# A change to a kernel

A Trainium2 kernel in raw Bass. Each change is traced through the code before it is run; then its result is given, and at the end why.

## The inputs

From the reference program:

~~~python
kernel_name = 'mk_perceiver_d2_seqx_r4_b8f390'
~~~

The reference program's inputs, by name, type and shape:

~~~text
x: float32 [16, 64, 256]
ctx_1024: float32 [16, 1601, 256]
mask_BxS_ik1: int32 [16, 64]
L0_xattn_Wq: float32 [256, 256]
L0_xattn_bq: float32 [256]
L0_xattn_Wk: float32 [256, 256]
L0_xattn_bk: float32 [256]
L0_xattn_Wv: float32 [256, 256]
L0_xattn_bv: float32 [256]
L0_xattn_Wfc: float32 [256, 256]
L0_xattn_bfc: float32 [256]
L0_attn_W_DQ: float32 [128, 16]
L0_attn_W_UQ: float32 [16, 128]
L0_attn_W_DKV: float32 [256, 16]
L0_attn_W_UKV: float32 [32, 256]
L0_attn_W_QR: float32 [64, 16]
L0_attn_W_KR: float32 [64, 16]
L0_attn_W_O: float32 [16, 16]
L0_attn_q_norm_w: float32 [16]
L0_attn_k_norm_w: float32 [16]
L0_ffn_tile_sigs: float32 [8, 32]
L0_ffn_W: float32 [8, 256, 256]
L0_ffn_b: float32 [8, 256]
L1_xattn_Wq: float32 [256, 256]
L1_xattn_bq: float32 [256]
L1_xattn_Wk: float32 [256, 256]
L1_xattn_bk: float32 [256]
L1_xattn_Wv: float32 [256, 256]
L1_xattn_bv: float32 [256]
L1_attn_W_in: float32 [2056, 256]
L1_attn_conv_w: float32 [512, 1, 4]
L1_attn_conv_b: float32 [512]
L1_attn_A_log: float32 [8, 64]
L1_attn_D: float32 [8]
L1_attn_dt_bias: float32 [8]
L1_attn_W_out: float32 [256, 512]
L1_ffn_gate_w: float32 [64, 256]
L1_ffn_gate_bias: float32 [64]
L1_ffn_We_gate: float32 [64, 256, 128]
L1_ffn_We_up: float32 [64, 256, 128]
L1_ffn_We_down: float32 [64, 128, 256]
L1_ffn_Ws_gate: float32 [256, 128]
L1_ffn_Ws_up: float32 [256, 128]
L1_ffn_Ws_down: float32 [128, 256]
~~~

## The kernel

This version passes the check below. Parts that the changes do not touch are left out, as marked.

~~~python
import math
from contextlib import ExitStack
import numpy as np
import concourse.bass as bass
from concourse import mybir
F32 = mybir.dt.float32
I32 = mybir.dt.int32
BF16 = mybir.dt.bfloat16
ALU = mybir.AluOpType
ACT = mybir.ActivationFunctionType
AX = mybir.AxisListType.X
ds = bass.ds
P = 128
B, S, D = 16, 64, 256
T = B * S
NT = T // P
DH = D // P
NK = 1601
KC = NK // P
# ... lines 20 to 27 left out
E, FE = 64, 128
# ... lines 29 to 36 left out
def wait(eng, sem, value):
    if isinstance(value, int) and value <= 0:
        return
    eng.wait_ge(sem, value)
def perceiver(nc, a, out):
    with ExitStack() as ctx:
        def sb(name, shape, dt=F32, own=ctx, side="left"):
            return own.enter_context(nc.sbuf_tensor(name, shape, dt, side=side))
        def sem(name, own=ctx):
            return own.enter_context(nc.semaphore(name))
        ps = ctx.enter_context(nc.psum_tensor("ps", [P, 8, 512], F32))
# ... lines 48 to 50 left out
        ident = sb("ident", [P, P])
# ... lines 52 to 56 left out
        xn_rows = nc.dram_tensor("xn_rows", (T, D), F32).ap()
        ffn_rows = nc.dram_tensor("ffn_rows_dram", (T, D), F32).ap()
        y_rows = nc.dram_tensor("y_rows", (P * P + T * 8, D), F32).ap()
# ... lines 60 to 123 left out
        def issue(eng, loads):
            for dst, src, s in loads:
                eng.dma_start(dst, src).then_inc(s, 16)
        def joined_weights(l, w, r, banks, st, side):
            wq, wk, bq, bk = (w[k] for k in ("wq", "wk", "bq", "bk"))
            b_turn, b_joined, b_small = banks
            class joined:
# ... lines 131 to 161 left out
                def act_queries(act):
                    act.wait_ge(s_wt, 2 * r + 1)
                    nc.scalar.copy(joined.turned[:].rearrange("p h d -> p (h d)"), ps[:, b_turn, :]).then_inc(s_wf, 1)
                    act.wait_ge(s_wp, 4 * r + 1)
                    nc.scalar.copy(joined.small[:, D + 1:D + 3], ps[:, b_small, D + 1:D + 3])
                    nc.scalar.copy(wq[:].rearrange("p h d -> p (h d)"), ps[:, b_joined, :]).then_inc(s_wc, 1)
                def act_constants(act):
                    act.wait_ge(s_wp, 4 * r + 2)
                    nc.scalar.copy(joined.small[:, 0:D + 1], ps[:, b_small, 0:D + 1]).then_inc(s_wc, 1)
# ... lines 171 to 197 left out
        def load_columns(eng, q, u, ctxT, s):
            eng.dma_start(ctxT[:, u, :, :, :].rearrange("p b h k -> p (b h) k"),
                          a["ctx_T"][ds(q * 4, 4), :, :].rearrange("x p k -> p x k")).then_inc(s[u], 16)
        def load_rows(eng, q, u, ctxN, s):
# ... lines 202 to 204 left out
            eng.dma_start(ctxN[0:KR, u, :, KC, :],
                          a["ctx_1024"][ds(q * 2, 2), KC * P:NK, :].rearrange("b p d -> p b d")).then_inc(s[u], 16)
# ... lines 207 to 233 left out
        def cross_attention(l, weights, masked, bufs, sync_first, sync_second, prep=None, arrive=None):
# ... lines 235 to 253 left out
            first, second, third = (0, 2), (2, 4), (4, 8)
# ... lines 255 to 263 left out
            def vec_queries(dve, tiles, place, counts):
                t0, t1 = tiles
                for e in range(DH):
# ... lines 267 to 269 left out
                    src = ps[:, bank, col:col + (t1 - t0) * P].rearrange("p (j t) -> p j t", j=t1 - t0)
# ... lines 271 to 289 left out
            with nc.Block(no_gpsimd_drain=True) as block:
# ... lines 291 to 301 left out
                def pe_transposes(pe, p, u):
                    pe.wait_ge(s_ex, (p + p0) + 1)
                    for g, (c0, c1) in enumerate(groups):
# ... lines 305 to 308 left out
                        for c in range(c0, c1):
                            k = P if c < KC else KR
                            src = prob[:, u, c:KC * P:KC] if c < KC else prob[:, u, KC * P:NK]
# ... lines 312 to 326 left out
                def pe_ut(pe, p, u):
                    pe.wait_ge(s_un, (p + p0) + 1)
                    wait(pe, s_uc, (p + p0))
                    for h in range(DH):
                        mm = pe.transpose(ps[:, 7, h * P:(h + 1) * P], un[:, u, h * P:(h + 1) * P], ident[:])
# ... lines 332 to 346 left out
                def _(pe):
# ... lines 348 to 354 left out
                    pe_queries(pe, first, place_first)
# ... lines 356 to 362 left out
                    pe_queries(pe, second, place_second, False)
                    pe.wait_ge(s_q2, 6 * r + 4)
                    pe_transposes(pe, 0, 0)
                    def step(p, u, q, qb):
                        pe_scores(pe, p, u, q)
                        if isinstance(p, int) and p == 1:
# ... lines 369 to 372 left out
                        if masked and isinstance(p, int) and p == 2:
                            pe_join_values(pe)
                        pe_pv(pe, p - 1, 1 - u, qb)
                        if isinstance(p, int) and p == 1:
                            pe.wait_ge(s_q2, 6 * r + 6)
                        pe_transposes(pe, p, u)
                        if masked and isinstance(p, int) and p == 2:
                            pe.wait_ge(s_wc, 3)
                        pe_ut(pe, p - 1, 1 - u)
                        if masked and isinstance(p, int) and p == 1:
                            pe.wait_ge(w["loaded2"], w["loads2"])
                            joined.pe_turn(pe, wv, 6)
                        if not (isinstance(p, int) and p < 2):
                            pe_out(pe, p - 2, u)
                    step(1, 1, 0, 0)
                    step(2, 0, 1, 0)
                    with pe.Fori(1, NT // 2 - 1) as i:
                        step(i * 2 + 1, 1, i, i)
                        step(i * 2 + 2, 0, i + 1, i)
                    step(NT - 1, 1, NT // 2 - 1, NT // 2 - 1)
# ... lines 393 to 408 left out
                def vec_max(dve, p, u):
# ... lines 410 to 412 left out
                    nc.vector.scalar_tensor_tensor(en[:, u:u + 1], mx[:, u:u + 1], 1.0 / 16, rowc[:, ds(p, 1)], ALU.mult, ALU.add)
                    dve.drain()
                    nc.vector.tensor_tensor(nb[:, u:u + 1], rowc[:, ds(p, 1)], en[:, u:u + 1], ALU.subtract).then_inc(s_mx, 1)
                def copy_group(eng, op, p, u, g, s):
                    c0, c1 = groups[g]
                    eng.wait_ge(s_pt, 4 * (p + p0) + g + 1)
                    if not (isinstance(p, int) and p < 2):
# ... lines 420 to 423 left out
                def vec_norm(dve, p, u):
                    dve.wait_ge(s_pv, (p + p0) + 1)
                    if not (isinstance(p, int) and p < 2):
# ... lines 427 to 430 left out
                def vec_residual(dve, p):
                    dve.wait_ge(s_omm, p + p0 + 1)
                    nc.vector.tensor_tensor(xt[:, ds(p, 1), :], xt[:, ds(p, 1), :], ps[:, 6:7, D:2 * D], ALU.add).then_inc(s_res, 1)
# ... lines 434 to 450 left out
                def _(dve):
# ... lines 452 to 473 left out
                    vec_queries(dve, first, place_first, (1, 2))
                    norm_moments(dve, plan, 1, 5)
                    vec_constants(dve, *first)
                    norm_apply(dve, plan, 1)
                    vec_max(dve, 0, 0)
                    vec_queries(dve, second, place_second, (3, 3))
# ... lines 480 to 482 left out
                    def step(p, u):
                        if masked and isinstance(p, int) and p == 2:
# ... lines 485 to 487 left out
                        if isinstance(p, int) and p == 1:
# ... lines 489 to 492 left out
                        if isinstance(p, int) and p == 2:
                            dve.wait_ge(s_bias, NT * r + NT)
                        if not (isinstance(p, int) and p < 2):
                            vec_residual(dve, p - 2)
                    step(1, 1)
                    step(2, 0)
                    with dve.Fori(1, NT // 2 - 1) as i:
                        step(i * 2 + 1, 1)
                        step(i * 2 + 2, 0)
                    if prep:
                        prep.constants(dve)
                    step(NT - 1, 1)
# ... lines 505 to 515 left out
                def act_exp(act, p, u):
                    act.wait_ge(s_mx, (p + p0) + 1)
                    if not (isinstance(p, int) and p < 2):
# ... lines 519 to 522 left out
                def act_ut(act, p, u):
                    act.wait_ge(s_ut, p + p0 + 1)
                    nc.scalar.copy(UT[:, u, :, :], ps[:, 7, 0:D].rearrange("p (h t) -> p h t", h=DH)).then_inc(s_uc, 1)
                @block.scalar
                def _(act):
# ... lines 528 to 534 left out
                    copy_group(act, nc.scalar.copy, 0, 0, 0, s_pca)
                    copy_group(act, nc.scalar.copy, 0, 0, 2, s_pca)
                    norm_copies(act, plan, 4, NT, late_place)
                    def step(p, u):
                        act_exp(act, p, u)
                        if masked and isinstance(p, int) and p == 2:
                            act.wait_ge(s_wp, 4)
                            nc.scalar.copy(wv[:].rearrange("p h d -> p (h d)"), ps[:, 7, :]).then_inc(s_wc, 1)
                        copy_group(act, nc.scalar.copy, p, u, 0, s_pca)
                        copy_group(act, nc.scalar.copy, p, u, 2, s_pca)
                        act_ut(act, p - 1, 1 - u)
                    step(1, 1)
                    if masked:
                        act.wait_ge(s_wt, 2)
                        nc.scalar.copy(turned[:].rearrange("p h d -> p (h d)"), ps[:, 6, :]).then_inc(s_wf, 1)
                    step(2, 0)
                    with act.Fori(1, NT // 2 - 1) as i:
                        step(i * 2 + 1, 1)
                        step(i * 2 + 2, 0)
                    step(NT - 1, 1)
# ... lines 555 to 560 left out
                def _(pool):
                    def load_q(p, u):
                        if not (isinstance(p, int) and p < 2):
                            pool.wait_ge(s_sc, (p + p0) - 1)
                        nc.gpsimd.tensor_copy(qcur[:, u, :, :], Q2[:, ds(p, 1), :, :].rearrange("p o h t -> p (o h) t")).then_inc(s_qc, 1)
# ... lines 566 to 586 left out
                def _(sp):
                    def step(p, u, last=False):
# ... lines 589 to 591 left out
                        if not (isinstance(p, int) and p < 1):
# ... lines 593 to 595 left out
                    step(0, 0)
                    step(1, 1)
                    sync_second(sp)
                    with sp.Fori(1, NT // 2 - 1) as i:
                        step(i * 2, 0)
                        step(i * 2 + 1, 1)
                    step(NT - 2, 0, True)
# ... lines 603 to 616 left out
        def latent_preparation(w, st, sem):
# ... lines 618 to 640 left out
            class prep:
# ... lines 642 to 652 left out
                choice = own("choice", [1, 8], I32)
                myrank = own("myrank", [NTILE, 1])
                def composites(pe):
# ... lines 656 to 666 left out
                    pe.transpose(ps[:, 4, 3 * P:4 * P], hpad[:].rearrange("p x n -> p (x n)"), ident[:])
# ... lines 668 to 675 left out
                def keep_scores(act):
                    act.wait_ge(s_rs, 1)
                    nc.scalar.copy(order[:].rearrange("p t s -> p (t s)"), ps[:, 7, :])
                def constants(dve):
# ... lines 680 to 686 left out
                    nc.vector.tensor_reduce(fourths[:], ident[:].rearrange("p (x n) -> p x n", n=8), AX, ALU.add)
                    nc.vector.tensor_tensor(prep.hmask[:], c_head[:, 0:4], c_head[:, 4:8], ALU.add)
                    nc.vector.tensor_copy(prep.identb[:], ident[:])
# ... lines 690 to 692 left out
                    for i, x in enumerate((w["qn"], w["kn"])):
                        nc.vector.tensor_tensor(wpick[:, i, :, :], ident[:].rearrange("p (x d) -> p x d", d=16), bc(x[:], 1, 8), ALU.mult)
# ... lines 695 to 698 left out
                    nc.vector.tensor_tensor(ranks[:], ident[0:NTILE, 0:NTILE], rank[0:NTILE, :], ALU.mult)
# ... lines 700 to 730 left out
        def latent_and_ffn(w, prep, x1, sem):
# ... lines 732 to 742 left out
            def latent_attention():
# ... lines 744 to 927 left out
                with nc.Block(no_gpsimd_drain=True) as block:
# ... lines 929 to 938 left out
                    def _(pe):
# ... lines 940 to 951 left out
                        def turn(j):
                            u = j % 2
                            pe.wait_ge(s_ex, j + 1)
                            for g in range(2):
                                wait(pe, s_pc, 2 * j + g - 1)
                                for i in range(4):
                                    mm = pe.transpose(ps[:, 4 + g, i * P:(i + 1) * P],
                                                      sm[:, u, g, i // 2, 2 * (i % 2):2 * (i % 2) + 2, :].rearrange("p h k -> p (h k)"), ident[:])
# ... lines 960 to 1013 left out
                    def _(act):
                        for j in range(NT):
# ... lines 1016 to 1021 left out
                            for g in range(2):
                                act.wait_ge(s_pt, 2 * j + g + 1)
                                nc.scalar.copy(pT[:, u, 4 * g:4 * g + 4, :],
# ... lines 1025 to 1027 left out
            def routed_ffn(first, second, joined):
                st = ExitStack()
                RING = 3
# ... lines 1031 to 1045 left out
                with nc.Block(no_gpsimd_drain=True) as block:
                    def digits_of(eng, u):
                        return eng.value_load(choice[0:1, u // 2:u // 2 + 1], min_val=0, max_val=8 ** 8 - 1)
                    def place(eng, op, u, digits, which, s):
                        wait(eng, s_mm, u - RING + 1)
                        for g in which:
                            t = (digits >> (3 * (4 * (u % 2) + g))) & 7
                            op(wp[:, u % RING, g, :, :], wf[:, ds(t * DH, DH), :]).then_inc(s, 1)
# ... lines 1054 to 1059 left out
                    def _(sp):
                        first(sp)
# ... lines 1062 to 1066 left out
                        second(sp)
# ... lines 1068 to 1093 left out
                    def _(act):
# ... lines 1095 to 1102 left out
                        for u in range(16):
                            if u % 2 == 0:
                                digits = digits_of(act, u)
                            place(act, nc.scalar.copy, u, digits, by_act(u), s_wa)
                            if u in (4, 8):
                                take(act, nc.scalar.copy, u // 2 - 2, s_yo[0])
                            if u == 10:
                                move(0)
                        take(act, nc.scalar.copy, 4, s_yo[0])
                        take(act, nc.scalar.copy, 6, s_yo[0])
# ... lines 1113 to 1138 left out
            ctx_x1, w_x1, first, second = x1()
            arrive = routed_ffn(first, second, w_x1["joined"])
# ... lines 1141 to 1151 left out
        def state_space(w, w_moe, sync_first):
# ... lines 1153 to 1176 left out
            chosen = c_lvl[:].bitcast(I32)
# ... lines 1178 to 1231 left out
            with nc.Block(no_gpsimd_drain=True) as block:
# ... lines 1233 to 1265 left out
                def _(pe):
# ... lines 1267 to 1293 left out
                    def turn(j):
# ... lines 1295 to 1298 left out
                        for c in range(CI):
                            mm = pe.transpose(ps[:, 4 + j % 4, c * P:(c + 1) * P], xc[:, c, j * P:(j + 1) * P], ident[:])
# ... lines 1301 to 1359 left out
                    def out(j, first, last):
                        for c in range(first, last):
# ... lines 1362 to 1364 left out
                    def turn_normalised(p):
                        pe.wait_ge(s_xn, lr * NT + p + 1)
                        wait(pe, s_cp, lr * NT + p - 1 if p >= 2 else 0)
                        for x in range(2):
                            for h in range(DH):
                                mm = pe.transpose(ps[:, turn_banks[p], (2 * x + h) * P:(2 * x + h + 1) * P], xn[:, 2 * p + x, h * P:(h + 1) * P], ident[:])
# ... lines 1371 to 1402 left out
                def _(act):
# ... lines 1404 to 1409 left out
                    def evict(i):
                        act.wait_ge(s_pm, i + 1)
                        src = ps[:, 2 * slot[i]:2 * slot[i] + 2, :].rearrange("p a n -> p (a n)")
                        m = columns[i]
                        c = m % CI
                        if m < CI:
                            nc.scalar.copy(xi[:, c, :, 3:S + 3], src.rearrange("p (b s) -> p b s", s=S)).then_inc(s_ev, 1)
                        elif m < 2 * CI:
                            nc.scalar.activation(sz[:, c, :], src, ACT.Silu).then_inc(s_ev, 1)
                        else:
                            nc.scalar.copy((bT if m < 3 * CI else cT)[:, c, :], src).then_inc(s_ev, 1)
# ... lines 1421 to 1424 left out
                    def decay_quarter(c, q):
                        dst = dec[:, c % 2, 2 * q:2 * q + 2, :, :].rearrange("p j l t -> p (j l t)")
                        if c == 1:
                            act.wait_ge(s_ld[1][q // 2], 32)
                            src = dst
                        else:
                            act.wait_ge(s_lq[q], 32 * (c - 1))
                            act.wait_ge(s_g, (c - 1) * NT // 2)
                            src = stage[c][q].rearrange("p j l t -> p (j l t)")
                        nc.scalar.activation(dst, src, ACT.Exp, scale=aneg[:, c:c + 1]).then_inc(s_e, 1)
                    def begin(g):
                        act.wait_ge(s_g, g + 1)
                        wait(act, s_y, g - 1)
                        nc.scalar.copy(gm[:, g % 2, :, :], two_pairs(g)[:, :, WHOLE:PC]).then_inc(s_gi, 1)
# ... lines 1439 to 1444 left out
                    for c in range(CI):
                        act.wait_ge(s_cv, c + 1)
                        nc.scalar.activation(xc[:, c, :], xc[:, c, :], ACT.Silu).then_inc(s_cs, 1)
# ... lines 1448 to 1455 left out
                    for p in range(NT // 2):
                        act.wait_ge(s_tr, lr * NT + p + 1)
                        nc.scalar.copy(xnT[:, :, 2 * p * P:2 * (p + 1) * P].rearrange("p h (x t) -> p x h t", x=2),
# ... lines 1459 to 1462 left out
                def factors(eng, e, c, h, side, src, s, levels=range(LV)):
                    eng.wait_ge(s_e, exps_for(c, h))
                    for l in levels:
                        w = 32 >> l
                        f = dec[:, c % 2, 4 * h:4 * h + 4, l, :].rearrange("p j (k r w) -> p j k r w", r=2, w=w)[:, :, :, side, :]
                        g = src[:, c, 4 * h * P:(4 * h + 4) * P].rearrange("p (j k r w) -> p j k r w", j=4, r=2, w=w)[:, :, :, side, :]
# ... lines 1469 to 1485 left out
                def _(dve):
# ... lines 1487 to 1520 left out
                    def convolve(c):
# ... lines 1522 to 1524 left out
                        for k in range(3):
                            dve.drain()
                            last = nc.vector.scalar_tensor_tensor(acc, xi[:, c, :, k:k + S], cw[:, 4 * c + k:4 * c + k + 1], acc,
# ... lines 1528 to 1625 left out
        def experts(w):
# ... lines 1627 to 1650 left out
            sloti = own("sloti", [P, 3, NT, 8], I32)
# ... lines 1652 to 1659 left out
            codei = own("codei", [P, P], I32)
            codef = own("codef", [P, P])
            home = own("home", [P, P])
            idxt = own("idxt", [P, P], I32)
            rowt = own("rowt", [P, P], I32)
# ... lines 1665 to 1669 left out
            first = own("first", [P, E])
# ... lines 1671 to 1677 left out
            counti = own("counti", [P, 2], I32)
            count = own("count", [P, 2])
            by_ring = own("by_ring", [P, 2])
            etab = own("etab", [1, 3, P], I32)
            RING = 8
            LEAST, MOST = 4, 12
            LEAST2, MOST2 = 1, E // 16
            trip = own("trip", [1, 2], I32)
            hs = own("hs", [P, 2, FE])
            hh = own("hh", [P, 2, FE])
            hT = own("hT", [P, 2, FE])
            up = own("up", [P, 2, FE])
            ysh = own("ysh", [P, 2, D])
            s_gu2, s_si2, s_hh2, s_ht2, s_hc2, s_dn2, s_yc2, s_ya2 = (sem("shared_" + n) for n in (
                "gate_up", "silu", "hidden", "transposed", "copied", "down", "result_copied", "added"))
# ... lines 1693 to 1701 left out
            with nc.Block(no_gpsimd_drain=True) as block:
                @block.sync
                def _(sp):
                    sp.dma_start(xn_rows.rearrange("(j p) d -> p j d", p=P), xn[:]).then_inc(s_rows, 16)
                @block.tensor
                def _(pe):
# ... lines 1708 to 1714 left out
                    for j in range(NT + 2):
                        if j == NT - 1:
                            count_choices()
                        if j < NT:
                            wait(pe, s_hh2, j - 1)
                            for h in range(DH):
                                mm = pe.matmul(ps[:, 4 + j % 2, 0:2 * FE], xnT[:, h, j * P:(j + 1) * P], wsgu[:, h, :],
                                               start=h == 0, stop=h == DH - 1)
                            mm.then_inc(s_gu2, 1)
                        if 1 <= j < NT + 1:
                            pe.wait_ge(s_hh2, j)
                            wait(pe, s_hc2, j - 1)
                            pe.transpose(ps[:, 6, 0:P], hh[:, (j - 1) % 2, :], ident[:]).then_inc(s_ht2, 1)
                        if j >= 2:
                            pe.wait_ge(s_hc2, j - 1)
                            wait(pe, s_yc2, j - 2)
                            pe.matmul(ps[:, 7, 0:D], hT[:, j % 2, :], wsd[:], start=True, stop=True).then_inc(s_dn2, 1)
                    pe.wait_ge(s_ow, 1)
                    for x in range(3):
                        mm = pe.matmul(ps[0:1, 3, x * P:(x + 1) * P], owner[:, x:x + 1], ident[:], start=True, stop=True)
# ... lines 1735 to 1743 left out
                def _(act):
                    for j in range(NT + 2):
                        if j < NT:
                            act.wait_ge(s_gu2, j + 1)
                            wait(act, s_hh2, j - 1)
                            nc.scalar.copy(up[:, j % 2, :], ps[:, 4 + j % 2, FE:2 * FE])
                            nc.scalar.activation(hs[:, j % 2, :], ps[:, 4 + j % 2, 0:FE], ACT.Silu).then_inc(s_si2, 1)
                        if 1 <= j < NT + 1:
                            act.wait_ge(s_ht2, j)
                            wait(act, s_dn2, j - 2)
                            nc.scalar.copy(hT[:, (j - 1) % 2, :], ps[:, 6, 0:P]).then_inc(s_hc2, 1)
                        if j >= 2:
                            act.wait_ge(s_dn2, j - 1)
                            wait(act, s_ya2, j - 3)
                            nc.scalar.copy(ysh[:, j % 2, :], ps[:, 7, 0:D]).then_inc(s_yc2, 1)
# ... lines 1759 to 1763 left out
                def _(pool):
                    for j in range(NT + 1):
                        if j < NT:
                            pool.wait_ge(s_si2, j + 1)
                            wait(pool, s_ht2, j - 1)
                            nc.gpsimd.tensor_tensor(hh[:, j % 2, :], hs[:, j % 2, :], up[:, j % 2, :], ALU.mult).then_inc(s_hh2, 1)
# ... lines 1770 to 1774 left out
                def _(dve):
# ... lines 1776 to 1847 left out
                    nc.vector.tensor_tensor(first[:], through[:], whole[:], ALU.subtract)
# ... lines 1849 to 1854 left out
                    nc.vector.tensor_scalar(first[:], first[:], float(P), 1.0, ALU.mult, ALU.add)
# ... lines 1856 to 1875 left out
                    nc.vector.tensor_tensor(slot1[:], ps[:, 1, :].rearrange("p (j e) -> p j e", e=E), bc(first[:], 1, NT), ALU.add)
# ... lines 1877 to 1902 left out
                        nc.vector.tensor_tensor(marked[:, u, 1], of_tile[:, u], pairs_of(order8[:, j * 8:(j + 1) * 8]), ALU.mult).then_inc(s_oh, 1)
                    dve.wait_ge(s_et, 1)
                    nc.vector.tensor_copy(etab[:].rearrange("o x t -> o (x t)"), ps[0:1, 3, 0:3 * P])
                    dve.wait_ge(s_im, NT)
                    token, code = ps[:, 4, 0:P], ps[:, 4, P:2 * P]
                    nc.vector.tensor_copy(codei[:], code)
                    dve.drain()
                    nc.vector.tensor_scalar(codei[:], codei[:], 3, None, ALU.arith_shift_right)
                    nc.vector.tensor_copy(home[:], code)
                    dve.drain()
                    nc.vector.tensor_copy(codef[:], codei[:])
                    nc.vector.scalar_tensor_tensor(home[:], token, 8.0, home[:], ALU.mult, ALU.add)
                    dve.drain()
                    nc.vector.scalar_tensor_tensor(home[:], codef[:], float(8 * P - 8), home[:], ALU.mult, ALU.add)
                    dve.drain()
                    nc.vector.tensor_tensor(rowt[:], home[:], c_spare[:], ALU.max)
# ... lines 1919 to 1937 stand in the diff
            s_wl2 = [sem(f"tile_second_weights_loaded{m}") for m in range(RING)]
# ... lines 1939 to 1949 stand in the diff
            def halves_rounds(eng):
                return LEAST2 + eng.value_load(trip[0:1, 1:2], min_val=0, max_val=MOST2 - LEAST2)
            def run_rounds(eng, one, first, last):
                pairs = (last - first - 1) >> 1
                with eng.Fori(0, pairs) as q:
                    for r in range(2):
                        one(q * 2 + (first + r))
                with eng.Fori(first + pairs * 2, last) as g:
                    one(g)
            def run(eng, step, lag):
                for n in range(PEEL):
                    step(n, n % RING, n // RING, lambda k, n=n: n >= k)
                rounds = whole_rounds(eng) + halves_rounds(eng)
                def one(g):
                    for m in range(RING):
                        step(g * RING + m, m, g, lambda k: True)
# ... lines 1966 to 2055 stand in the diff
                        k, third = i // 3, i % 3
                        if third == 0:
                            nc.vector.tensor_tensor(pick[:], slot1[:], bc(slots8[:, :, k], 2, E), ALU.is_equal)
                        elif third == 1:
                            nc.vector.tensor_tensor(pick[:], pick[:], cwt[:], ALU.mult)
                        else:
                            nc.vector.tensor_reduce(w8[:, :, k], pick[:], AX, ALU.add)
# ... lines 2063 to 2134 stand in the diff
                        experts_of = [sp.value_load(etab[0:1, x, ds(n, 1)], min_val=0, max_val=E - 1) for x in pairs]
                        wait(sp, s_dn, n - RING + 1)
                        for x, e in zip(pairs, experts_of):
                            dst, signal = (wset2, s_wl2[m]) if x == 2 else (wset, s_wl[m])
                            sp.dma_start(dst[:, m, 0:2, :].rearrange("p h f -> p (h f)"),
                                         a["moe_gate_up"][ds(e, 1), :, :].rearrange("o p f -> p (o f)")).then_inc(signal, 16)
                            sp.dma_start(dst[:, m, 2, :],
                                         a["L1_ffn_We_down"][ds(e, 1), :, :].rearrange("o p f -> p (o f)")).then_inc(signal, 16)
                    for n in range(PEEL):
                        load(n, n % RING, (0,))
                    first = whole_rounds(sp)
                    second = halves_rounds(sp)
                    with sp.Fori(PEEL // RING, first) as g:
                        for m in range(RING):
                            load(g * RING + m, m, (0,))
                    total = first + second
                    with sp.Fori(first, total) as g:
                        for m in range(RING):
                            load(g * RING + m, m, (1, 2))
            rings.close()
            yg = own("yg", [P, NT, 8 * D])
# ... lines 2156 to 2170 stand in the diff
                            sp.dma_start(yg[:, j, :], src).then_inc(s_yg[j], 16)
                        else:
                            sp.dma_start(yg[:, j, 0:4 * D], src[:, 0:4 * D]).then_inc(s_yg[j], 16)
                            sp.dma_start(yg[:, j, 4 * D:8 * D], src[:, 4 * D:8 * D]).then_inc(s_yl2, 16)
                @block.tensor
                def _(pe):
                    for j in range(1, NT, 2):
                        pe.wait_ge(s_yg[j], 16)
                        pe.wait_ge(s_dg, j // 2 + 1)
                        for k in range(8):
                            if j == NT - 1 and k == 4:
                                pe.wait_ge(s_yl2, 16)
                            mm = pe.matmul(ps[:, j // 2, 0:D], diag[:, j // 2, k, :], yg[:, j, k * D:(k + 1) * D],
                                           start=k == 0, stop=k == 7)
                        mm.then_inc(s_ws, 1)
                @block.scalar
                def _(act):
                    for j in range(1, NT, 2):
                        for k in range(8):
                            ins = nc.scalar.activation(diag[:, j // 2, k, :], ident[:], ACT.Copy, scale=w8[:, j, k:k + 1])
# ... lines 2191 to 2219 left out
        def x0_first(sp):
            sp.dma_start(ident[:], a["c_ident"]).then_inc(s_const, 16)
# ... lines 2222 to 2232 left out
        def x1_memory():
            bufs1 = context_buffers("x1", x1)
            w_x1, loads_x1 = weights_x1(x1)
            def first(sp):
# ... lines 2237 to 2239 left out
            def second(sp):
                load_columns(sp, 1, 1, bufs1[1], s_ctxT)
                load_rows(sp, 1, 1, bufs1[0], s_ctx)
            return bufs1, w_x1, first, second
# ... lines 2244 to 2260 left out
def _constants():
# ... lines 2262 to 2287 left out
    c["c_col"] = r.astype(f)[:, None].copy()
    c["c_before"] = (r[:, None] < r[None, :]).astype(f)
    tile, row = np.broadcast_to(np.arange(NT), (P, NT)), np.broadcast_to(r[:, None], (P, NT))
    c["c_tok"] = np.stack([tile * P, row, P * P + tile * P * 8, row * 8], 2).reshape(P, 4 * NT).astype(f)
# ... lines 2292 to 2295 left out
def _arrays(inputs):
# ... lines 2297 to 2331 left out
    gate_up = np.concatenate([t["L1_ffn_We_gate"], t["L1_ffn_We_up"]], 2).reshape(E, DH, P, 2 * FE)
    lay["moe_gate_up"] = np.ascontiguousarray(gate_up.swapaxes(1, 2)).reshape(E, P, DH * 2 * FE)
# ... lines 2334 to 2349 left out
~~~

## The check

Each version is built for the chip and then run in the instruction-level simulator with its race detector on. The run must end, and the outputs must be finite and agree with the reference within bounds. A version can fail by a data race, a semaphore race, a deadlock, NaN or inf, wrong values, a read of memory that it has not written, or a refusal by the build. The simulator fills memory that was never written with NaN and refuses most reads of bytes that still belong to an earlier tile. The race detector takes semaphore waits and drains, with what follows from them, as order. Queue order serves between TensorE's matmuls and transposes, except in the row-tile case below; on another engine it does not order a compute instruction's write after an earlier compute instruction's read, whatever the distance. It also counts as data races, when nothing orders them, two engines on one PSUM bank and 32-partition quadrant, reads included; two matmuls from different row tiles of one tiling mode into one bank and quadrant; and two Pool instructions in which different Q7 cores both read or both write the same 16 partitions, the cores being counted from each operand's start partition. A wait on an engine's compute instruction covers its earlier compute instructions. Most reads of SBUF or PSUM bytes last written under another tensor's name are refused, padding included.

## Change 1, to the kernel above

~~~diff
--- before.py
+++ after.py
@@ -1919,19 +1919,21 @@
                     nc.vector.tensor_scalar(idxt[:], home[:], float(-P * P), 0.0, ALU.add, ALU.max)
                     dve.drain()
                     nc.vector.tensor_scalar(idxt[:], idxt[:], 3, None, ALU.arith_shift_right)
+            diag = own("diag", [P, NT // 2, 8, P])
             rings = ExitStack()
             ring = lambda name, shape, dt=F32: sb("moe_" + name, shape, dt, own=rings)
-            xg = ring("xg", [P, 4, D])
-            xgT = ring("xgT", [P, 2, DH, P])
+            xg = ring("xg", [P, RING, D])
+            xgT = ring("xgT", [P, 4, DH, P])
             wset = ring("wset", [P, RING, 3, D])
             wset2 = ring("wset_second", [P, RING, 3, D])
-            idx = ring("idx", [P, 4], I32)
-            row = ring("row", [P, 4], I32)
-            ysb = ring("ysb", [P, 4, D])
-            hrow = ring("hrow", [P, 2, FE])
+            idx = ring("idx", [P, RING], I32)
+            row = ring("row", [P, RING], I32)
+            ysb = ring("ysb", [P, RING, D])
+            silu = ring("silu", [P, 4, FE])
+            hidT = ring("hidT", [P, RING, FE])
             s_ic = sem("tile_index_ready")
             s_rw = sem("tile_result_rows_ready")
-            s_ga = [sem(f"tile_gathered{m}") for m in range(4)]
+            s_ga = [sem(f"tile_gathered{m}") for m in range(RING)]
             s_xt = sem("tile_rows_transposed")
             s_xc = sem("tile_rowsT_copied")
             s_wl = [sem(f"tile_weights_loaded{m}") for m in range(RING)]
@@ -1939,11 +1941,9 @@
             s_gu = sem("tile_gate_up")
             s_si = sem("tile_silu")
             s_hh = sem("tile_hidden")
-            s_hx = sem("tile_hidden_transposed")
-            s_hc = sem("tile_hiddenT_copied")
             s_dn = sem("tile_down")
             s_yc = sem("tile_result_copied")
-            s_ys = [sem(f"tile_stored{m}") for m in range(4)]
+            s_ys = [sem(f"tile_stored{m}") for m in range(RING)]
             PEEL = 16
             def whole_rounds(eng):
                 return LEAST + eng.value_load(trip[0:1, 0:1], min_val=0, max_val=MOST - LEAST)
@@ -1966,90 +1966,73 @@
                 run_rounds(eng, one, PEEL // RING, rounds)
                 for r in range(lag):
                     step(rounds * RING + r, r, rounds, lambda k, r=r: k > r)
-            def slots(m, k):
-                return (m - k) % 4, (m - k) % 2
-            def weight_slot(m, k):
-                return (m - k) % RING
+            GU, DOWN, AHEAD = 2, 6, 7
             def turn_of(g, m, k):
-                return g * (RING // 4) + (m - k) // 4
-            def weight_turn(g, m, k):
                 return g + (m - k) // RING
             def early(k):
-                return isinstance(k, int) and k < 4
+                return isinstance(k, int) and k < RING
             with nc.Block(no_gpsimd_drain=True) as block:
                 @block.tensor
                 def _(pe):
                     def transposes(n, m, g):
-                        k, (a4, a2) = n, slots(m, 0)
-                        pe.wait_ge(s_ga[a4], (turn_of(g, m, 0) + 1) * 16)
+                        k, a8, b = n, m % RING, m % 2
+                        pe.wait_ge(s_ga[a8], (turn_of(g, m, 0) + 1) * 16)
                         wait(pe, s_xc, k - 1)
                         for h in range(DH):
-                            mm = pe.transpose(ps[:, a2, h * P:(h + 1) * P], xg[:, a4, h * P:(h + 1) * P], ident[:])
+                            mm = pe.transpose(ps[:, b, h * P:(h + 1) * P], xg[:, a8, h * P:(h + 1) * P], ident[:])
                         mm.then_inc(s_xt, 1)
                     def gate_up(n, m, g, late):
-                        k, (a4, a2) = n - 1, slots(m, 1)
+                        k, a8, a4 = n - GU, (m - GU) % RING, (m - GU) % 4
                         pe.wait_ge(s_xc, k + 1)
-                        aw = weight_slot(m, 1)
-                        pe.wait_ge(s_wl[aw], (weight_turn(g, m, 1) + 1) * 32)
+                        pe.wait_ge(s_wl[a8], (turn_of(g, m, GU) + 1) * 32)
                         if late is not None:
-                            pe.wait_ge(s_wl2[aw], (weight_turn(late, m, 1) + 1) * 32)
-                        wait(pe, s_hh, k - 1)
+                            pe.wait_ge(s_wl2[a8], (turn_of(late, m, GU) + 1) * 32)
+                        wait(pe, s_hh, k - 3)
                         n_ = P if late is None else P // 2
-                        for h in range(DH):
+                        for x in range(2):
                             for c, src in enumerate((wset,) if late is None else (wset, wset2)):
-                                mm = pe.matmul(ps[c * n_:(c + 1) * n_, 2 + a2, 0:2 * FE], xgT[:, a2, h, c * n_:(c + 1) * n_],
-                                               src[:, aw, h, :], start=h == 0, stop=h == DH - 1)
+                                for h in range(DH):
+                                    mm = pe.matmul(ps[:, 2 + a4, x * P + c * n_:x * P + (c + 1) * n_], src[:, a8, h, x * FE:(x + 1) * FE],
+                                                   xgT[:, a4, h, c * n_:(c + 1) * n_], start=h == 0, stop=h == DH - 1)
                         mm.then_inc(s_gu, 1)
-                    def turn_hidden(n, m):
-                        k, (a4, a2) = n - 2, slots(m, 2)
+                    def down(n, m, g, late):
+                        k, a8, b = n - DOWN, (m - DOWN) % RING, (m - DOWN) % 2
                         pe.wait_ge(s_hh, k + 1)
-                        wait(pe, s_hc, k - 1)
-                        pe.transpose(ps[:, 6 + a2, 0:P], hrow[:, a2, :], ident[:]).then_inc(s_hx, 1)
-                    def down(n, m, g, late):
-                        k, (a4, a2) = n - 3, slots(m, 3)
-                        pe.wait_ge(s_hc, k + 1)
-                        aw = weight_slot(m, 3)
                         wait(pe, s_yc, k - 1)
                         n_ = P if late is None else P // 2
                         for c, src in enumerate((wset,) if late is None else (wset, wset2)):
-                            mm = pe.matmul(ps[c * n_:(c + 1) * n_, 4 + a2, 0:D], hT[:, a2, c * n_:(c + 1) * n_], src[:, aw, 2, :],
+                            mm = pe.matmul(ps[c * n_:(c + 1) * n_, 6 + b, 0:D], hidT[:, a8, c * n_:(c + 1) * n_], src[:, a8, 2, :],
                                            start=True, stop=True)
                         mm.then_inc(s_dn, 1)
                     for n in range(PEEL):
                         transposes(n, n % RING, n // RING)
-                        if n >= 1:
+                        if n >= GU:
                             gate_up(n, n % RING, n // RING, None)
-                        if n >= 2:
-                            turn_hidden(n, n % RING)
-                        if n >= 3:
+                        if n >= DOWN:
                             down(n, n % RING, n // RING, None)
                     def one(g):
                         for m in range(RING):
                             transposes(g * RING + m, m, g)
                             gate_up(g * RING + m, m, g, None)
-                            turn_hidden(g * RING + m, m)
                             down(g * RING + m, m, g, None)
                     first = whole_rounds(pe)
                     second = halves_rounds(pe)
                     run_rounds(pe, one, PEEL // RING, first)
                     for m in range(RING):
                         transposes(first * RING + m, m, first)
-                        gate_up(first * RING + m, m, first, 0 if m >= 1 else None)
-                        turn_hidden(first * RING + m, m)
-                        down(first * RING + m, m, first, 0 if m >= 3 else None)
+                        gate_up(first * RING + m, m, first, 0 if m >= GU else None)
+                        down(first * RING + m, m, first, 0 if m >= DOWN else None)
                     with pe.Fori(1, second) as late:
                         g = first + late
                         for m in range(RING):
                             transposes(g * RING + m, m, g)
                             gate_up(g * RING + m, m, g, late)
-                            turn_hidden(g * RING + m, m)
                             down(g * RING + m, m, g, late)
                     total = first + second
-                    gate_up(total * RING, 0, total, second)
-                    for r in range(2):
-                        turn_hidden(total * RING + r, r)
+                    for r in range(DOWN):
+                        if r < GU:
+                            gate_up(total * RING + r, r, total, second)
                         down(total * RING + r, r, total, second)
-                    down(total * RING + 2, 2, total, second)
                 @block.vector
                 def _(dve):
                     def weight_third(i):
@@ -2063,72 +2046,71 @@
                         dve.drain()
                     def step(n, m, g, live):
                         if live(0):
-                            k, (a4, a2) = n, slots(m, 0)
+                            k, a8 = n, m
                             if not early(k):
-                                dve.wait_ge(s_ga[a4], turn_of(g, m, 0) * 16)
-                            nc.vector.tensor_scalar(idx[:, a4:a4 + 1], idxt[:, ds(k, 1)], 0, None, ALU.add).then_inc(s_ic, 1)
-                        if isinstance(n, int) and n == 3:
+                                dve.wait_ge(s_ga[a8], turn_of(g, m, 0) * 16)
+                            nc.vector.tensor_scalar(idx[:, a8:a8 + 1], idxt[:, ds(k, 1)], 0, None, ALU.add).then_inc(s_ic, 1)
+                        if isinstance(n, int) and n == AHEAD - 1:
                             for i in range(8):
                                 weight_third(i)
-                        if live(3):
-                            k, (a4, a2) = n - 3, slots(m, 3)
+                        lag = AHEAD
+                        if live(lag):
+                            k, a4, b = n - lag, (m - lag) % 4, (m - lag) % 2
                             dve.wait_ge(s_xt, k + 1)
-                            wait(dve, s_gu, k - 1)
-                            nc.vector.tensor_copy(xgT[:, a2, :, :], ps[:, a2, 0:D].rearrange("p (h t) -> p h t", h=DH)).then_inc(s_xc, 1)
-                        if live(4):
-                            k, (a4, a2) = n - 4, slots(m, 4)
+                            wait(dve, s_gu, k - 3)
+                            nc.vector.tensor_copy(xgT[:, a4, :, :], ps[:, b, 0:D].rearrange("p (h t) -> p h t", h=DH)).then_inc(s_xc, 1)
+                        lag = AHEAD + GU + 1
+                        if live(lag):
+                            k, a8, a4 = n - lag, (m - lag) % RING, (m - lag) % 4
                             dve.wait_ge(s_si, k + 1)
-                            wait(dve, s_hx, k - 1)
-                            nc.vector.tensor_tensor(hrow[:, a2, :], hs[:, a2, :], ps[:, 2 + a2, FE:2 * FE], ALU.mult).then_inc(s_hh, 1)
-                        if live(5):
-                            k, (a4, a2) = n - 5, slots(m, 5)
-                            dve.wait_ge(s_hx, k + 1)
-                            wait(dve, s_dn, k - 1)
-                            nc.vector.tensor_copy(hT[:, a2, :], ps[:, 6 + a2, 0:P]).then_inc(s_hc, 1)
-                        if live(6):
-                            k, (a4, a2) = n - 6, slots(m, 6)
+                            wait(dve, s_dn, k - 5)
+                            nc.vector.tensor_tensor(hidT[:, a8, :], silu[:, a4, :], ps[:, 2 + a4, P:2 * P], ALU.mult).then_inc(s_hh, 1)
+                        lag = AHEAD + DOWN - 1
+                        if live(lag):
+                            k, a8 = n - lag, (m - lag) % RING
                             if not early(k):
-                                dve.wait_ge(s_ys[a4], turn_of(g, m, 6) * 16)
-                            nc.vector.tensor_scalar(row[:, a4:a4 + 1], rowt[:, ds(k, 1)], 0, None, ALU.add).then_inc(s_rw, 1)
-                        if isinstance(n, int) and 4 <= n < 16:
-                            for i in ((n + 4,) if n < 12 else (2 * n - 8, 2 * n - 7)):
+                                dve.wait_ge(s_ys[a8], turn_of(g, m, lag) * 16)
+                            nc.vector.tensor_scalar(row[:, a8:a8 + 1], rowt[:, ds(k, 1)], 0, None, ALU.add).then_inc(s_rw, 1)
+                        if isinstance(n, int) and 7 <= n < 16:
+                            for i in ((n + 1,) if n < 9 else (2 * n - 8, 2 * n - 7)):
                                 weight_third(i)
-                    run(dve, step, 6)
+                    run(dve, step, AHEAD + DOWN - 1)
                 @block.scalar
                 def _(act):
                     def step(n, m, g, live):
                         if live(0):
-                            k, (a4, a2) = n, slots(m, 0)
+                            k, a4 = n, m % 4
                             act.wait_ge(s_gu, k + 1)
-                            wait(act, s_hh, k - 1)
-                            nc.scalar.activation(hs[:, a2, :], ps[:, 2 + a2, 0:P], ACT.Silu).then_inc(s_si, 1)
-                        if live(2):
-                            k, (a4, a2) = n - 2, slots(m, 2)
+                            wait(act, s_hh, k - 3)
+                            nc.scalar.activation(silu[:, a4, :], ps[:, 2 + a4, 0:P], ACT.Silu).then_inc(s_si, 1)
+                        lag = DOWN - GU
+                        if live(lag):
+                            k, a8, b = n - lag, (m - lag) % RING, (m - lag) % 2
                             act.wait_ge(s_dn, k + 1)
                             if not early(k):
-                                act.wait_ge(s_ys[a4], turn_of(g, m, 2) * 16)
-                            nc.scalar.copy(ysb[:, a4, :], ps[:, 4 + a2, 0:D]).then_inc(s_yc, 1)
-                    run(act, step, 2)
+                                act.wait_ge(s_ys[a8], turn_of(g, m, lag) * 16)
+                            nc.scalar.copy(ysb[:, a8, :], ps[:, 6 + b, 0:D]).then_inc(s_yc, 1)
+                    run(act, step, DOWN - GU)
                 @block.gpsimd
                 def _(pool):
                     def step(n, m, g, live):
                         if live(0):
-                            a4, a2 = slots(m, 0)
                             ready = nc.gpsimd.to_reg(n + 1)
                             pool.wait_ge(s_rows, 16)
                             pool.wait_ge(s_ic, ready)
-                            nc.gpsimd.indirect_dma_start(out=xg[:, a4, :], out_offset=None, in_=xn_rows,
-                                                         in_offset=bass.IndirectOffsetOnAxis(ap=idx[:, a4:a4 + 1], axis=0)
-                                                         ).then_inc(s_ga[a4], 16)
-                        if live(7):
-                            a4, a2 = slots(m, 7)
-                            ready = nc.gpsimd.to_reg(n - 6)
+                            nc.gpsimd.indirect_dma_start(out=xg[:, m, :], out_offset=None, in_=xn_rows,
+                                                         in_offset=bass.IndirectOffsetOnAxis(ap=idx[:, m:m + 1], axis=0)
+                                                         ).then_inc(s_ga[m], 16)
+                        lag = AHEAD + DOWN + 1
+                        if live(lag):
+                            a8 = (m - lag) % RING
+                            ready = nc.gpsimd.to_reg(n - (lag - 1))
                             pool.wait_ge(s_rows, 16)
                             pool.wait_ge(s_yc, ready)
                             pool.wait_ge(s_rw, ready)
-                            nc.gpsimd.indirect_dma_start(out=y_rows, out_offset=bass.IndirectOffsetOnAxis(ap=row[:, a4:a4 + 1], axis=0),
-                                                         in_=ysb[:, a4, :], in_offset=None).then_inc(s_ys[a4], 16)
-                    run(pool, step, 7)
+                            nc.gpsimd.indirect_dma_start(out=y_rows, out_offset=bass.IndirectOffsetOnAxis(ap=row[:, a8:a8 + 1], axis=0),
+                                                         in_=ysb[:, a8, :], in_offset=None).then_inc(s_ys[a8], 16)
+                    run(pool, step, AHEAD + DOWN + 1)
                 @block.sync
                 def _(sp):
                     def load(n, m, pairs):
@@ -2156,15 +2138,14 @@
             s_yg = [sem(f"moe_collected{r}") for r in range(NT)]
             s_yl2 = sem("moe_collected_last_choices")
             s_ya = sem("moe_result_added")
-            diag = own("diag", [P, NT // 2, 8, P])
             s_dg = sem("moe_weight_diagonals")
             s_ws = sem("moe_weighted_sum")
             with nc.Block(no_gpsimd_drain=True) as block:
                 @block.sync
                 def _(sp):
                     rounds = whole_rounds(sp) + halves_rounds(sp)
-                    for m in range(4):
-                        sp.wait_ge(s_ys[m], rounds * (RING // 4 * 16))
+                    for m in range(RING):
+                        sp.wait_ge(s_ys[m], rounds * 16)
                     for j in range(NT):
                         src = y_rows[P * P + j * 8 * P:P * P + (j + 1) * 8 * P, :].rearrange("(p k) d -> p (k d)", k=8)
                         if j < NT - 1:
~~~

### Trace

1. Hunks in order.
- Allocation: `diag` moves ahead of `rings`. `xg`, `idx`, `row`, `ysb` go from 4 to 8 slots, `xgT` from 2 to 4. `hrow` goes; `silu` (4 slots) and `hidT` (8) arrive. `s_ga` and `s_ys` grow from 4 to 8.
- `s_hx`, `s_hc` removed.
- PE: gate/up computed transposed into banks 2 to 5, down into banks 6 and 7, transposes in banks 0 and 1; `GU, DOWN, AHEAD = 2, 6, 7`; `turn_hidden` removed.
- DVE: lags 0, 7, 10, 13; `weight_third` schedule changed.
- ACT: lags 0 and 4. Pool: lags 0 and 14.
- Last block: SP waits eight `s_ys` for `rounds * 16`.

2. Shapes. Gate/up takes stationary `src[:, a8, h, x * FE:(x + 1) * FE]`, 128x128, and moving `xgT[:, a4, h, ...]`, 128 by 128 or 64. The output is [FE, tokens]: gate in columns 0:128, up in 128:256. The load puts `concatenate([gate, up], 2)` into `wset`, so x=0 is gate. Down uses `hidT` [FE, tokens] as stationary and `src[:, a8, 2, :]` [FE, 256] as moving, giving [tokens, D] as before. The hidden transpose is therefore not needed.

3. Accumulation: do the groups sharing a bank clear each other? The Trainium skill's PSUM page says a `first_mm` matmul clears bits over the whole bank and written quadrants, but not data. The loop order is x, then c, then `for h in range(DH)`, so each group ends before the next `start`. At most one group is open, and the finished columns keep their data. In down, the two halves each use one matmul, on partitions 0:64 and 64:128.

4. PE bank reuse. Transposes n waits `s_xc >= n-1`, so copy n-2 has left bank n%2. Gate_up k waits `s_hh >= k-3`, so product k-4 is done, and product k-4 itself waited for silu k-4; bank 2+k%4 is free of both readers. Down k waits `s_yc >= k-1`, so copy k-2 has left bank 6+k%2. ACT reads a gate bank first, and DVE reads it only after `s_si >= k+1`; ACT returns to that bank for k+4, behind `s_gu`, itself behind `s_hh`. No two engines meet in a bank.

5. Can gather n overwrite `xg[:, m]` before transposes n-8 has read it? Pool waits `s_ic >= n+1`. DVE writes idx n at step n; at step n-1 it did the copy of tile n-1-7 = n-8 behind `dve.wait_ge(s_xt, k + 1)`. For n=8 the copy of tile 0 is in step 7, and `live(7)` is true there. AHEAD=7 with RING=8 is exactly enough, so `s_xt` orders the read before the gather.

6. `idx` slot: `dve.wait_ge(s_ga[a8], turn_of(g, m, 0) * 16)`; n=8 gives 16, n=16 gives 32, so gather n-8 has landed. The index read belongs to that completed gather.

7. `xgT` slot k%4: `s_gu >= k-3` means gate_up k-4 is done. `silu` slot k%4: ACT waits `s_hh >= k-3`. `hidT` slot k%8: DVE waits `s_dn >= k-5`, down k-6 done, stricter than the k-8 needed. Each wait also orders the write after the older write of that slot.

8. `ysb`: ACT k=8 (n=12, g=1, m=4) has turn 1, wait 16: store 0 done. n=16, k=12: turn 2+(-4//8)=1, slot 4, wait 16, right. `row`: the peel covers k up to 2. Loop g=2, m=0 has k=3, turn 2+(-13//8)=0, a wait for 0, which passes and is right because slot 3 has no earlier store. m=5 has k=8, turn 1, wait 16. Each `s_ys` slot has one store in flight, because store k+8 needs `s_yc` of a copy that waited for store k.

9. Tails. `for r in range(lag)` now runs r to 12 on DVE and 13 on Pool, past RING. Does an unreduced m index a slot out of bounds? `idx[:, a8]` with a8=m and `xg[:, m]` sit under `live(0)`, which is `0 > r`, false. The other slots use `%`. PE's tail has gate_up for r=0,1 and down for r=0..5, finishing tiles N-2, N-1 and N-6..N-1.

10. Weights. Load n waits `s_dn >= n-7`, down n-8 done. Gate_up m<2 in round g waits (g-1+1)*32, else (g+1)*32. With `late`, the first half tile enters at m=2, and down at m=6, both late=0; the final two gate_ups wait second*32. Down's weights were awaited by its own gate_up.

11. Deadlock? PE step n+2 needs DVE copy n at step n+7 for gate_up n. Up to there DVE needs products up to n-3, thus silu n-3, gate_up n-3 at PE step n-1. It also needs gathers up to n-1 and row n-6, with stores up to n-14. Pool reaches gather n+7 after store n-8, which needs row n-8 (DVE step n+5) and copy n-8 (ACT step n-4, down n-8 at PE step n-2). ACT copy k needs store k-8 at Pool step k+6, whose gather needs idx k+6; DVE step k+5 before it needs silu k-5 only. All point to earlier work, so no cycle. In the tail DVE itself waits on no `s_ga`.

12. `weight_third`: n=6 does 0..7, n=7,8 do 8,9, n=9..15 do 10..23. All 24, in order, each ending in the printed `dve.drain()`.

13. `diag` and the phase end. New rings: 8+4+24+24+8+2+4 KiB = 74 KiB plus 64 bytes. `yg` is 64 KiB and overlays part of them, written only after all `s_ys[m] >= rounds * 16`; a slot gets one store per round, so the value is exact. Under the old order `diag` would now overlap the rings' upper end, which ACT writes without a store wait. Below the rings it does not. `diag` is written in full for j//2 = 0..3 before PE reads it.

14. Space: phase use is 90 KiB with `diag`, against 80 KiB for `yg` plus `diag` before. The rest of the tensors are partly left out, so the total cannot be formed. Six more semaphores net; their total is also not printed. No printed line still uses `hrow`, `s_hx`, `s_hc` or `slots`. `hidT`'s product has one PSUM input, legal for VectorE.

15. Weighing. No fault found. The riskiest access is the gather into `xg[:, m]`, closed by `dve.wait_ge(s_xt, k + 1)` one step before the index write. What remains open is capacity of SBUF and semaphores. The forecast is that the check passes.

Verdict before the run: it passes the check (chance of passing: 82 in 100).

### Result

The version passed the check. It also gave the right result on a Trainium2 chip.

## Why change 1 passed

A near version read memory that it had not written, or went out of bounds:

~~~text
RuntimeError: Attempt to read data for sbuf tensor moe_ysb (id: 218) accessed memory that's potentially conflicting with
  - moe_diag (line 44, 
~~~

From that version to this one:

~~~diff
--- before.py
+++ after.py
@@ -1920,4 +1920,5 @@
                     dve.drain()
                     nc.vector.tensor_scalar(idxt[:], idxt[:], 3, None, ALU.arith_shift_right)
+            diag = own("diag", [P, NT // 2, 8, P])
             rings = ExitStack()
             ring = lambda name, shape, dt=F32: sb("moe_" + name, shape, dt, own=rings)
@@ -2138,5 +2139,4 @@
             s_yl2 = sem("moe_collected_last_choices")
             s_ya = sem("moe_result_added")
-            diag = own("diag", [P, NT // 2, 8, P])
             s_dg = sem("moe_weight_diagonals")
             s_ws = sem("moe_weighted_sum")
~~~

The easiest place to break was the memory under `rings`. `rings.close()` frees it, yet Pool's indirect stores from `in_=ysb[:, a8, :]` may still be reading. In the last block SP waits `sp.wait_ge(s_ys[m], rounds * 16)` for all eight slots before `yg` is loaded, so `yg` may overlay them. The printed ACT loop writes `diag` with no such wait.

What keeps it right is `diag = own("diag", [P, NT // 2, 8, P])` placed before `rings = ExitStack()`: its bytes never belong to the rings.

The near version differs only in allocating `diag` after `yg`. The rings now hold 74 KiB + 64 bytes, and `yg` covers 64 KiB. If allocations stack in code order, `diag` starts at 64 KiB, while `ysb` lies from 60 KiB + 64 bytes to 68 KiB + 64 bytes. The message names exactly that pair, a read of `moe_ysb` against `moe_diag`; the reader is likely the indirect store.

The old kernel had `diag` late as well. By the same sum its rings took 59 KiB + 32 bytes, below the end of `yg`, so `diag` lay beyond them. The rule, that most reads of bytes last written under another tensor's name are refused, comes from the check and the message. The near version on a chip: not run.

The trace in hindsight. The forecast was right; step 13 decided it and foresaw the near version's failure.

False words:
- Step 1, "lags 0, 7, 10, 13": the last is `AHEAD + DOWN - 1` = 12.
- Step 8, "k up to 2": up to 3. "m=0 has k=3, turn 2+(-13//8)", "slot 3": k=4, 2+(-12//8)=0, slot 4. "m=5 has k=8": m=4.
- Step 9, "r to 12 on DVE": to 11.
- Step 11, "products up to n-3": n-4 before copy n. "DVE step n+5": n+4. "silu k-5 only": that step also waits on `s_ga`, `s_xt`, `s_gu`, `s_dn` and `s_ys`.

The conclusions survive these. The increments of `s_dg` in step 13 and step 14's totals rested on left-out lines. The pass settles that SBUF and semaphores suffice.

To carry over. When buffers in a scope that is closed and reused grow, recompute which later tensor lands on them, and check that each engine writing it, not only the DMA queue, waits for the last asynchronous read of the old bytes.
